# A change to a kernel

A Trainium2 kernel in raw Bass. Each change is traced through the code before it is run; then its result is given, and at the end why.

## The inputs

The reference program's inputs, by name, type and shape:

~~~text
L0_attn_x: float32 [2, 2048, 256]
L0_attn_Wq: float32 [256, 256]
L0_attn_bq: float32 [256]
L0_attn_Wk: float32 [256, 256]
L0_attn_bk: float32 [256]
L0_attn_Wv: float32 [256, 256]
L0_attn_bv: float32 [256]
L0_attn_Wo: float32 [256, 256]
L0_attn_bo: float32 [256]
L0_ffn_gate_w: float32 [8, 256]
L0_ffn_wg: float32 [8, 128, 256]
L0_ffn_wu: float32 [8, 128, 256]
L0_ffn_wd: float32 [8, 256, 128]
L0_ffn_sg: float32 [128, 256]
L0_ffn_su: float32 [128, 256]
L0_ffn_sd: float32 [256, 128]
~~~

## The kernel

This version passes the check below.

~~~python
from contextlib import ExitStack
from itertools import chain
import numpy as np
import concourse.bass as bass
from concourse import mybir
from concourse.alu_op_type import AluOpType as ALU
ACT = mybir.ActivationFunctionType
AX = mybir.AxisListType
F32 = mybir.dt.float32
BF16 = mybir.dt.bfloat16
U32 = mybir.dt.uint32
F32R = mybir.dt.float32r
P = 128
BATCH, SEQ, DIM = 2, 2048, 256
HEADS, DH = 16, 16
EXPERTS, INTER = 8, 128
ALL_EXPERTS = EXPERTS + 1
TILES = SEQ // P
BLOCK = 512
BLOCKS = SEQ // BLOCK
TPB = BLOCK // P
CHUNKS = DIM // P
GROUP = 4
GROUPS = HEADS // GROUP
PARTS = 3
QK = 2 * DIM
Q_PARTS = (0, 0, 1, 1, 0, 2)
K_PARTS = (0, 1, 0, 1, 2, 0)
SLOT_ROWS = DH * len(Q_PARTS)
SCORE_ROWS = SLOT_ROWS + PARTS
V_STRIDE = DH + 1
COL_TILE = 32
V_COLS = (HEADS - 1) * V_STRIDE + COL_TILE
ALL_TILES = BATCH * TILES
ALL_BLOCKS = BATCH * BLOCKS
ALL_GROUPS = BATCH * GROUPS
BANK = 512
BANKS = 8
SCORE_BANKS = 3
MAX_BANKS = 4
SHIFT_LAG = 8
REDUCE_COST = 120
EPS = 1e-5
SOFTMAX_SCALE = 1.0 / (DH * HEADS) ** 0.5
MASKED = -1e30
PROJ_AHEAD = 6
MAX_PER_TILE = 5
MAX_PER_DRAIN = 10
MAX_PACE = 0.97
ONES_COLS = 256
ONES_ROWS = GROUP * SEQ // ONES_COLS
STACKS = 3
class Stage:
    def __init__(self, ctx, nc, name, step=1):
        self.sem = ctx.enter_context(nc.semaphore(name))
        self.step = step
        self.count = 0
    def done(self, instruction):
        self.count += self.step
        instruction.then_inc(self.sem, self.step)
        return self.sem, self.count
def wait(engine, *marks):
    for mark in marks:
        if mark is not None:
            engine.wait_ge(*mark)
def build_program(nc, t):
    with ExitStack() as ctx:
        e = Emitter(nc, t, ctx)
        with ExitStack() as early, ExitStack() as attention:
            late = ctx.enter_context(ExitStack())
            emit_attention(e, early, attention, late)
        e.experts.after_attention()
class Emitter:
    def __init__(self, nc, t, ctx):
        self.nc, self.t, self.ctx = nc, t, ctx
        self.stages = {}
        self.psum = ctx.enter_context(nc.psum_tensor("psum", [P, BANKS * BANK], F32))
        self.ident = self.sbuf("ident", [P, P])
        self.ident16 = self.sbuf("ident16", [P, P], BF16)
        self.tokens = self.sbuf("tokens", [P, ALL_TILES, DIM])
        self.b_out = self.sbuf("b_out", [P, DIM])
        self.eps = self.sbuf("eps", [P, 1])
        self.expert_ids = self.sbuf("expert_ids", [P, EXPERTS])
    def sbuf(self, name, shape, dtype=F32, room=None, side="left"):
        return (room or self.ctx).enter_context(self.nc.sbuf_tensor(name, shape, dtype, side=side))
    def bank(self, i, n=1):
        return self.psum[:, i * BANK:(i + n) * BANK]
    def stage(self, name):
        if name not in self.stages:
            self.stages[name] = Stage(self.ctx, self.nc, name)
        return self.stages[name]
    def dma_stage(self, name):
        if name not in self.stages:
            self.stages[name] = Stage(self.ctx, self.nc, name, 16)
        return self.stages[name]
def advance(work, steps=1):
    for _ in range(steps):
        next(work, None)
def emit_attention(e, early, attention, late):
    nc, t, bank, stage = e.nc, e.t, e.bank, e.stage
    pe, act, dve, pool, sp = nc.tensor, nc.scalar, nc.vector, nc.gpsimd, nc.sync
    def sbuf(name, shape, dtype=F32):
        return e.sbuf(name, shape, dtype, attention, "right")
    ones16 = sbuf("ones16", [ONES_ROWS, ONES_COLS], BF16)
    causal16 = sbuf("causal16", [P, P], BF16)
    probs = [sbuf(f"probs{i}", [P, BLOCK]) for i in range(2 * GROUP)]
    row_max = sbuf("row_max", [P, 2, TPB, GROUP, BLOCKS])
    shift = sbuf("shift", [P, TPB, GROUP])
    shift16 = sbuf("shift16", [P, TPB, PARTS, GROUP], BF16)
    shift_t = [sbuf(f"shift_t{i}", [PARTS * GROUP, BLOCK], BF16) for i in range(2)]
    recip = [sbuf(f"recip{i}", [P, TPB * GROUP]) for i in range(2)]
    o_t = [sbuf(f"o_t{i}", [P, BLOCK])[:] for i in range(2)]
    q_stack, k_stack = [None] * STACKS, [None] * STACKS
    def make_stack(i, room, side):
        q_stack[i] = e.sbuf(f"q_stack{i}", [P, GROUP, SEQ], BF16, room, side)
        k_stack[i] = e.sbuf(f"k_stack{i}", [P, GROUP, SEQ], BF16, room, side)
    v_aug = [e.sbuf("v_aug0", [P, TILES, V_COLS], F32, early, "left"), sbuf("v_aug1", [P, TILES, V_COLS])]
    make_stack(1, attention, "right")
    make_stack(0, early, "left")
    part_t = [stack[:].rearrange("p h n -> p (h n)")[:, 0:PARTS * 4 * BLOCK]
              .rearrange("p (n q) -> p n q", q=BLOCK) for stack in (q_stack[1], k_stack[1])]
    proj = ExitStack()
    w_qkv = e.sbuf("w_qkv", [P, CHUNKS, 3 * DIM], F32, proj)
    b_qkv = e.sbuf("b_qkv", [P, 3 * DIM], F32, proj)
    rot_cos = e.sbuf("rot_cos", [P, TILES, 2, DH], F32, proj)
    rot_sin = e.sbuf("rot_sin", [P, TILES, 2, DH], F32, proj)
    x_t = [e.sbuf(f"x_t{i}", [P, CHUNKS, BLOCK], F32, proj) for i in range(2)]
    work = e.tokens[:].rearrange("p n c -> p (n c)")
    qk_raw = [work[:, i * QK:(i + 1) * QK] for i in range(2)]
    qk_swap = [work[:, (2 + i) * QK:(3 + i) * QK] for i in range(2)]
    qk_rot = [work[:, (4 + i) * QK:(5 + i) * QK] for i in range(4)]
    part_at, part_room = 8 * QK, PARTS * QK // 2
    qk_part = [work[:, part_at + i * part_room:part_at + (i + 1) * part_room].bitcast(BF16)
               .rearrange("p (n c) -> p n c", n=PARTS) for i in range(4)]
    proj_in = None
    xt_in = [e.dma_stage(f"xt_in{i}") for i in range(2)]
    weights_in = e.dma_stage("weights_in")
    def load_x_t(blk):
        return xt_in[blk % 2].done(act.dma_start(
            x_t[blk % 2][:], t["x_t"][:, blk * BLOCK:(blk + 1) * BLOCK].rearrange("(c p) n -> p c n", p=P)))
    xt_marks = {}
    qk_in = e.dma_stage("w_qk_in")
    w_qk_in = [qk_in.done(queue.dma_start(w_qkv[:, c, 0:QK], t["w_qkv"][:, c, 0:QK]))
               for c, queue in enumerate((sp, act))][-1]
    xt_marks[0] = load_x_t(0)
    w_v_in = e.dma_stage("w_v_in").done(act.dma_start(w_qkv[:, :, QK:3 * DIM], t["w_qkv"][:, :, QK:3 * DIM]))
    for buf, name in ((b_qkv, "b_qkv"), (rot_cos, "rot_cos"), (rot_sin, "rot_sin"), (e.ident, "ident")):
        proj_in = weights_in.done(act.dma_start(buf[:], t[name]))
    xt_marks[1] = load_x_t(1)
    const_made = stage("const_made")
    ones_made = const_made.done(pool.memset(ones16[:], 1.0))
    zeros_made = const_made.done(pool.memset(causal16[:], 0.0))
    v_ones = [const_made.done(pool.memset(v[:], 1.0)) for v in v_aug]
    const_made.done(pool.memset(e.eps[:], EPS))
    for k in range(EXPERTS):
        const_made.done(pool.memset(e.expert_ids[:, k:k + 1], float(k)))
    wait(pool, zeros_made)
    e.consts = const_made.done(pool.affine_select(
        out=causal16[:], in_=causal16[:], pattern=[[-1, P]], compare_op=ALU.is_ge, fill=MASKED,
        base=0, channel_multiplier=1))
    wait(dve, proj_in)
    e.ident_made = stage("ident_cast").done(dve.tensor_copy(e.ident16[:], e.ident[:]))
    parts_out = [e.dma_stage(f"parts_out{i}") for i in range(2)]
    parts_dram = t["parts_dram"]
    qk_of, v_of, raw_of, bias_of, swap_of, rot_of, cast0_of, cast1_of, part_of, tr_of, evac_of = ({} for _ in range(11))
    left0_of = {}
    parts_written = []
    def project(i):
        blk, at = divmod(i, TPB)
        if at == 1 and blk >= 1 and blk + 1 < ALL_BLOCKS:
            wait(act, v_of[blk * TPB - 1])
            xt_marks[blk + 1] = load_x_t(blk + 1)
        wait(pe, xt_marks[blk], w_qk_in, raw_of.get(i - 1))
        lhs = [x_t[blk % 2][:, c, at * P:(at + 1) * P] for c in range(CHUNKS)]
        for c in range(CHUNKS):
            mm = pe.matmul(bank(0)[:, 0:QK], lhs[c], w_qkv[:, c, 0:QK], start=(c == 0), stop=(c == CHUNKS - 1))
        qk_of[i] = stage("pe_qk").done(mm)
        wait(pe, w_v_in, bias_of.get(i - 1))
        for c in range(CHUNKS):
            mm = pe.matmul(bank(1)[:, 0:DIM], lhs[c], w_qkv[:, c, QK:QK + DIM],
                           start=(c == 0), stop=(c == CHUNKS - 1))
        v_of[i] = stage("pe_v").done(mm)
    def add_bias(i):
        raw, swp, rot = qk_raw[i % 2], qk_swap[i % 2], qk_rot[i % 4]
        wait(dve, qk_of[i], swap_of.get(i - 2))
        raw_of[i] = stage("dve_bias").done(dve.tensor_tensor(raw, bank(0)[:, 0:QK], b_qkv[:, 0:QK], ALU.add))
        wait(dve, v_of[i])
        bias_of[i] = stage("dve_bias").done(dve.tensor_tensor(
            v_aug[i // TILES][:, i % TILES, 0:HEADS * V_STRIDE].rearrange("p (h d) -> p h d", h=HEADS)[:, :, 0:DH],
            bank(1)[:, 0:DIM].rearrange("p (h d) -> p h d", h=HEADS),
            b_qkv[:, QK:QK + DIM].rearrange("p (h d) -> p h d", h=HEADS), ALU.add))
        wait(pool, raw_of[i], rot_of.get(i - 2), part_of.get(i - 4))
        pool.tensor_tensor(
            rot.rearrange("p (a h d) -> p a h d", a=2, h=HEADS),
            raw.rearrange("p (a h d) -> p a h d", a=2, h=HEADS),
            rot_cos[:, i % TILES, :, :].unsqueeze(2).to_broadcast([P, 2, HEADS, DH]), ALU.mult)
        pair = "p (a h f e) -> p a h f e"
        raw5 = raw.rearrange(pair, a=2, h=HEADS, e=2)
        swp5 = swp.rearrange(pair, a=2, h=HEADS, e=2)
        sin4 = rot_sin[:, i % TILES, :, :].rearrange("p a (f e) -> p a f e", e=2)
        for k in range(2):
            op = pool.tensor_tensor(
                swp5[:, :, :, :, k], raw5[:, :, :, :, 1 - k],
                sin4[:, :, :, k].unsqueeze(2).to_broadcast([P, 2, HEADS, DH // 2]), ALU.mult)
        swap_of[i] = stage("pool_rot").done(op)
    def rotate(i):
        rot, part = qk_rot[i % 4], qk_part[i % 4]
        wait(dve, swap_of[i])
        rot_of[i] = stage("dve_rot").done(dve.tensor_tensor(rot, rot, qk_swap[i % 2], ALU.add))
        wait(act, rot_of[i], tr_of.get(i - 4))
        cast0_of[i] = stage("act_part").done(act.copy(part[:, 0, :], rot))
    def split(i):
        rot, part = qk_rot[i % 4], qk_part[i % 4]
        wait(dve, cast0_of[i])
        left0_of[i] = stage("dve_left").done(dve.tensor_tensor(rot, rot, part[:, 0, :], ALU.subtract))
        wait(act, left0_of[i])
        cast1_of[i] = stage("act_part").done(act.copy(part[:, 1, :], rot))
    def split_last(i):
        wait(dve, cast1_of[i])
        part_of[i] = stage("dve_part").done(dve.tensor_tensor(
            qk_part[i % 4][:, 2, :], qk_rot[i % 4], qk_part[i % 4][:, 1, :], ALU.subtract))
    def transpose_parts(i):
        blk, at = divmod(i, TPB)
        wait(pe, part_of[i], evac_of.get(i - 1))
        tb = bank(2, 2).bitcast(BF16)
        part = qk_part[i % 4]
        for n in range(PARTS * 4):
            tr = pe.transpose(tb[:, n * P:(n + 1) * P], part[:, n // 4, (n % 4) * P:(n % 4 + 1) * P],
                              e.ident16[:])
        tr_of[i] = stage("pe_part_t").done(tr)
        wait(act, tr_of[i])
        if at == 0 and blk >= 2:
            wait(act, parts_written[blk - 2])
        evac_of[i] = stage("act_part_t").done(act.copy(
            part_t[blk % 2][:, :, at * P:(at + 1) * P],
            tb[:, 0:PARTS * 4 * P].rearrange("p (n q) -> p n q", q=P)))
        if at == TPB - 1:
            wait(sp, evac_of[i])
            parts_written.append(parts_out[blk % 2].done(sp.dma_start(
                parts_dram[:, :, blk * BLOCK:(blk + 1) * BLOCK].rearrange("n p q -> p n q"),
                part_t[blk % 2])))
    pipeline = ((0, project), (4, transpose_parts), (0, add_bias), (1, rotate), (2, split), (3, split_last))
    drain = 4
    def projection_step(i):
        for lag, work_on in pipeline:
            if 0 <= i - lag < ALL_TILES:
                work_on(i - lag)
    stack_in = [e.dma_stage(f"stack_in{i}") for i in range(STACKS)]
    stack_free = {}
    stacks = {}
    def load_stack(n, written):
        b, g = divmod(n, GROUPS)
        half = n % STACKS
        wait(sp, *written, *stack_free.get(n - STACKS, ()))
        tok = slice(b * SEQ, (b + 1) * SEQ)
        row0 = g * GROUP * DH
        for dst, which, order in ((k_stack[half], 1, K_PARTS), (q_stack[half], 0, Q_PARTS)):
            for slot, part in enumerate(order):
                src = parts_dram[part * 4 + which * CHUNKS + row0 // P, row0 % P:row0 % P + GROUP * DH, tok]
                mark = stack_in[half].done(sp.dma_start(
                    dst[slot * DH:(slot + 1) * DH, :, :], src.rearrange("(h d) n -> d h n", d=DH)))
        for row in range(SLOT_ROWS, SCORE_ROWS):
            mark = stack_in[half].done(sp.dma_start(
                k_stack[half][row:row + 1, :, :].rearrange("r h (a c) -> r (h a) c", c=ONES_COLS), ones16[:]))
        stacks[n] = mark
    max_read = []
    shift_in = [e.dma_stage(f"shift_in{i}") for i in range(2)]
    shift_read, shift_rows = {}, {}
    def max_unit():
        turn = len(max_read)
        if turn >= MAX_BANKS:
            wait(pe, max_read[turn - MAX_BANKS])
        return bank(4 + turn % MAX_BANKS)
    def before(n, qb, back):
        return divmod(n * BLOCKS + qb - back, BLOCKS)
    def find_maxima(n, qb):
        qs, ks = q_stack[n % STACKS], k_stack[n % STACKS]
        if qb == 0:
            wait(pe, stacks[n], e.consts)
        found = row_max[:, qb % 2, :, :, :]
        for a in range(TPB):
            i = qb * TPB + a
            for j in range(GROUP):
                for kb in range(qb + 1):
                    unit = max_unit()
                    width = BLOCK if kb < qb else (a + 1) * P
                    if kb == qb:
                        pe.matmul(unit[:, width - P:width], e.ident16[:], causal16[:],
                                  start=True, stop=False, skip_group_check=True)
                    mm = pe.matmul(unit[:, 0:width], qs[0:SLOT_ROWS, j, i * P:(i + 1) * P],
                                   ks[0:SLOT_ROWS, j, kb * BLOCK:kb * BLOCK + width],
                                   start=kb < qb, stop=True, skip_group_check=True)
                    wait(dve, stage("pe_max").done(mm))
                    max_read.append(stage("dve_max").done(dve.tensor_reduce(
                        found[:, a, j, kb:kb + 1], unit[:, 0:width], AX.X, ALU.max)))
                    yield width + REDUCE_COST
        wait(dve, max_read[-1])
        made = stage("dve_shift").done(dve.tensor_reduce(
            shift[:], found[:, :, :, 0:qb + 1], AX.X, ALU.max, negate=True))
        wait(dve, made, shift_read.get(before(n, qb, 1)))
        for part in range(PARTS):
            made = stage("dve_shift").done(dve.tensor_copy(shift16[:, :, part, :], shift[:]))
            if part < PARTS - 1:
                wait(dve, made)
                wait(dve, stage("dve_shift").done(dve.tensor_tensor(
                    shift[:], shift[:], shift16[:, :, part, :], ALU.subtract)))
        split_of[n, qb] = made
        yield BLOCK
    split_of = {}
    def make_shift_rows(n, qb):
        unit = max_unit()
        wait(pe, split_of[n, qb])
        tb = unit.bitcast(BF16)[0:PARTS * GROUP, 0:BLOCK]
        for a in range(TPB):
            tr = pe.transpose(tb[:, a * P:(a + 1) * P], shift16[:, a, :, :], e.ident16[:])
        shift_read[n, qb] = stage("pe_shift_t").done(tr)
        rows = shift_t[qb % 2]
        wait(act, shift_read[n, qb], shift_rows.get(before(n, qb, 2)))
        copied = stage("act_shift_t").done(act.copy(rows[:], tb))
        max_read.append(copied)
        wait(sp, copied)
        for part in range(PARTS):
            shift_rows[n, qb] = shift_in[qb % 2].done(sp.dma_start(
                q_stack[n % STACKS][SLOT_ROWS + part:SLOT_ROWS + part + 1, :, qb * BLOCK:(qb + 1) * BLOCK],
                rows[part * GROUP:(part + 1) * GROUP, :]))
    def all_maxima():
        last = None
        for n in range(ALL_GROUPS):
            for qb in range(BLOCKS):
                for product_at, cost in enumerate(find_maxima(n, qb)):
                    if product_at == SHIFT_LAG and last is not None:
                        make_shift_rows(*last)
                        cost += BLOCK
                    yield cost
                last = (n, qb)
        make_shift_rows(*last)
        yield BLOCK
    unit_free = []
    exp_of, probs_read = {}, {}
    o_copied = []
    norm_of = []
    def next_unit():
        u = len(unit_free)
        if u >= SCORE_BANKS:
            wait(pe, unit_free[u - SCORE_BANKS])
        return bank(u % SCORE_BANKS)
    def attend(n, qb, kt, step):
        off = max(0, kt * P - qb * BLOCK)
        first, last = kt == (qb + 1) * TPB - 1, kt == 0
        b, g = divmod(n, GROUPS)
        for j in range(GROUP):
            wait(pe, *exp_of[step, j])
        if first and o_copied:
            wait(pe, o_copied[-1])
        for j in range(GROUP):
            col = (g * GROUP + j) * V_STRIDE
            mm = pe.matmul(bank(3)[j * COL_TILE:(j + 1) * COL_TILE, off:BLOCK],
                           v_aug[b][:, kt, col:col + COL_TILE],
                           probs[step % 2 * GROUP + j][:, off:BLOCK],
                           start=first, stop=last, skip_group_check=True)
        probs_read[step] = stage("pe_attn").done(mm)
        if last:
            turn = len(o_copied)
            wait(act, probs_read[step])
            if turn >= 2:
                wait(act, o_turned[turn - 2])
            o_copied.append(stage("act_o").done(act.copy(o_t[turn % 2], bank(3))))
    o_turned = []
    def turn_output(n, qb):
        b, g = divmod(n, GROUPS)
        turn = len(o_turned)
        unit = next_unit()
        wait(pe, o_copied[turn])
        for a in range(TPB):
            tr = pe.transpose(unit[:, a * P:(a + 1) * P], o_t[turn % 2][:, a * P:(a + 1) * P], e.ident[:])
        o_turned.append(stage("pe_o").done(tr))
        wait(dve, o_turned[turn])
        heads = unit.rearrange("p (n d) -> p n d", d=COL_TILE)
        rc = recip[turn % 2]
        wait(dve, stage("dve_norm").done(dve.reciprocal(rc[:], heads[:, :, DH])))
        tile0 = b * TILES + qb * TPB
        norm_of.append(stage("dve_norm").done(dve.tensor_tensor(
            e.tokens[:, tile0:tile0 + TPB, g * GROUP * DH:(g + 1) * GROUP * DH]
            .rearrange("p n (h d) -> p n h d", d=DH),
            heads[:, :, 0:DH].rearrange("p (n h) d -> p n h d", n=TPB),
            rc[:].rearrange("p (n h) -> p n h", n=TPB).unsqueeze(3).to_broadcast([P, TPB, GROUP, DH]),
            ALU.mult)))
        unit_free.append(norm_of[-1])
    steps = [(n, qb, kt) for n in range(ALL_GROUPS) for qb in range(BLOCKS)
             for kt in reversed(range((qb + 1) * TPB))]
    steps_of_group = len(steps) // ALL_GROUPS
    def score(step, side_work):
        n, qb, kt = steps[step]
        off = max(0, kt * P - qb * BLOCK)
        qs, ks = q_stack[n % STACKS], k_stack[n % STACKS]
        for j in range(GROUP):
            unit = next_unit()
            mm = pe.matmul(unit[:, off:BLOCK], ks[0:SCORE_ROWS, j, kt * P:(kt + 1) * P],
                           qs[0:SCORE_ROWS, j, qb * BLOCK + off:(qb + 1) * BLOCK], start=True, stop=True)
            scored = stage("pe_score").done(mm)
            pr = probs[step % 2 * GROUP + j]
            wait(act, scored, probs_read.get(step - 2))
            exp_done = stage("act_exp").done(act.activation(
                pr[:, off:BLOCK], unit[:, off:BLOCK], ACT.Exp, scale=SOFTMAX_SCALE))
            unit_free.append(exp_done)
            exp_of[step, j] = (exp_done,)
            if kt >= qb * TPB:
                wait(pool, exp_done)
                exp_of[step, j] = (stage("pool_causal").done(pool.affine_select(
                    out=pr[:, off:off + P], in_=pr[:, off:off + P], pattern=[[1, P]],
                    compare_op=ALU.is_ge, fill=0.0, base=0, channel_multiplier=-1)),)
            side_work(BLOCK - off)
        return scored
    wait(pe, proj_in, e.ident_made)
    wait(dve, v_ones[0])
    wait(pool, proj_in)
    for i in range(TILES + drain):
        projection_step(i)
    wait(sp, ones_made)
    load_stack(0, parts_written[-2:])
    maxima = all_maxima()
    for i in range(TILES + drain, ALL_TILES + drain):
        projection_step(i)
        if i >= TILES + drain + PROJ_AHEAD:
            advance(maxima, MAX_PER_TILE if i < ALL_TILES else MAX_PER_DRAIN)
    projected = (bias_of[ALL_TILES - 1], evac_of[ALL_TILES - 1], part_of[ALL_TILES - 1])
    load_stack(1, parts_written[-2:])
    proj.close()
    make_stack(2, early, "left")
    wait(pe, *projected)
    wait(sp, *projected)
    load_stack(2, ())
    slots = [BLOCK - max(0, kt * P - qb * BLOCK) for _, qb, kt in steps for _ in range(GROUP)]
    group_cost = (GROUP * sum((i + 1) * P + (i // TPB + 1) * REDUCE_COST for i in range(TILES))
                  + 2 * BLOCKS * BLOCK)
    pace = MAX_PACE * group_cost * ALL_GROUPS / sum(slots[:steps_of_group * GROUP * (ALL_GROUPS - 1)])
    owed = 0.0
    side = maxima
    def side_work(columns):
        nonlocal owed
        owed += columns * pace
        while owed > 0:
            owed -= next(side, BLOCK)
    for step, (n, qb, kt) in enumerate(steps):
        if step % steps_of_group == 0:
            if 0 < n < ALL_GROUPS - STACKS + 1:
                load_stack(n + STACKS - 1, ())
            if n == ALL_GROUPS - 1:
                while (n, BLOCKS - 1) not in shift_rows:
                    next(maxima)
                early.close()
                e.experts = ExpertLayer(e, late, stack_free[n - 1])
                side = e.experts.beside_attention()
                pace = e.experts.cost_beside_attention() / sum(slots[-steps_of_group * GROUP:])
        if kt == (qb + 1) * TPB - 1:
            while (n, qb) not in shift_rows:
                next(maxima)
            wait(pe, shift_rows[n, qb])
        scored = score(step, side_work)
        if step >= 1:
            attend(*steps[step - 1], step - 1)
            if len(o_turned) < len(o_copied) and step >= 2 and steps[step - 2][2] == 0:
                turn_output(*steps[step - 2][:2])
        if step % steps_of_group == steps_of_group - 1:
            stack_free[n] = (scored,)
    attend(*steps[-1], len(steps) - 1)
    turn_output(*steps[-1][:2])
    for _ in side:
        pass
    e.attended = (norm_of[-1], probs_read[len(steps) - 1], exp_of[len(steps) - 1, GROUP - 1][0])
def product(pe, out, lhs, rhs, start=True, stop=True):
    pe.matmul(out, lhs[0], rhs[0], start=start, stop=False)
    pe.matmul(out, lhs[0], rhs[1], start=False, stop=False)
    return pe.matmul(out, lhs[1], rhs[0], start=False, stop=stop)
class ExpertLayer:
    WEIGHTS = (("w_out", (CHUNKS, DIM)), ("w_router", (CHUNKS, EXPERTS)),
               ("w_gate", (CHUNKS, ALL_EXPERTS * INTER)), ("w_up", (CHUNKS, ALL_EXPERTS * INTER)),
               ("w_down", (ALL_EXPERTS, DIM)))
    PIECE = ALL_EXPERTS * INTER
    def __init__(self, e, room, room_free):
        self.e, self.room = e, room
        self.x_res = [self.sbuf(f"x_res{i}", [P, TPB, DIM]) for i in range(2)]
        self.high, self.low, self.ready = {}, {}, {}
        for name, shape in self.WEIGHTS:
            self.high[name] = self.sbuf(name + "_high", [P, *shape], F32R)
            self.low[name] = self.sbuf(name + "_low", [P, *shape], F32R)
        self.raw = [self.sbuf(f"w_raw{i}", [P, self.PIECE]) for i in range(2)]
        self.attn_high = [self.sbuf(f"attn_high{i}", [P, CHUNKS, P], F32R) for i in range(2)]
        self.attn_low = [self.sbuf(f"attn_low{i}", [P, CHUNKS, P], F32R) for i in range(2)]
        self.stats = self.sbuf("stats", [P, ALL_TILES, 6])
        self.mean_var = self.sbuf("mean_var", [P, ALL_TILES, 2])
        self.rstd = self.sbuf("rstd", [P, ALL_TILES])
        self.x1_high = [self.sbuf("x1_high0", [P, CHUNKS, BLOCK], F32R)]
        self.x1_low = [self.sbuf("x1_low0", [P, CHUNKS, BLOCK], F32R)]
        self.small = {name: self.sbuf("router_" + name, [P, TPB, EXPERTS], U32 if name == "top_at" else F32)
                      for name in ("score", "top", "top_at", "top_atf", "pick", "pick2")}
        self.row_stat = self.sbuf("row_stat", [P, TPB])
        self.combine = [self.sbuf(f"combine{i}", [P, TPB, EXPERTS]) for i in range(2)]
        self.turned_of, self.high_of, self.low_of, self.res_of, self.out_of = {}, {}, {}, {}, {}
        self.biased_of, self.x_marks, self.known_of, self.ln1_of = {}, {}, {}, {}
        self.combined_of, self.x1_of, self.bank7_read = {}, {}, None
        self.h_of, self.low_h_of, self.silu_of, self.up_of, self.down_of, self.y_of = {}, {}, {}, {}, {}, {}
        self.x_in = [e.dma_stage(f"x_in{i}") for i in range(2)]
        self.raw_in = [e.dma_stage(f"w_raw_in{i}") for i in range(2)]
        for engine in (e.nc.sync, e.nc.vector, e.nc.scalar, e.nc.gpsimd):
            wait(engine, *room_free)
        self.b_out_in = e.dma_stage("b_out_in").done(e.nc.sync.dma_start(e.b_out[:], e.t["b_out"]))
        self.load_x(0)
        self.load_x(1)
    def sbuf(self, name, shape, dtype=F32):
        return self.e.sbuf(name, shape, dtype, self.room)
    def load_x(self, blk):
        e = self.e
        self.x_marks[blk] = self.x_in[blk % 2].done(e.nc.sync.dma_start(
            self.x_res[blk % 2][:],
            e.t["x"][blk * BLOCK:(blk + 1) * BLOCK, :].rearrange("(n p) c -> p n c", p=P)))
    def split_weights(self):
        e, dve, sp = self.e, self.e.nc.vector, self.e.nc.sync
        pieces = []
        for name, (n, m) in self.WEIGHTS:
            flat = [buf[:].rearrange("p n m -> p (n m)") for buf in (self.high[name], self.low[name])]
            src = e.t[name].rearrange("p n m -> p (n m)")
            for at in range(0, n * m, self.PIECE):
                cols = slice(at, min(at + self.PIECE, n * m))
                pieces.append((name, src[:, cols], flat[0][:, cols], flat[1][:, cols], cols.stop - at))
        done, loaded = [], []
        def load(k):
            if k < len(pieces):
                if k >= 2:
                    wait(sp, done[k - 2])
                loaded.append(self.raw_in[k % 2].done(
                    sp.dma_start(self.raw[k % 2][:, 0:pieces[k][4]], pieces[k][1])))
        load(0)
        load(1)
        for k, (name, _, high, low, width) in enumerate(pieces):
            raw = self.raw[k % 2][:, 0:width]
            wait(dve, loaded[k])
            wait(dve, e.stage("dve_w_high").done(dve.tensor_copy(high, raw)))
            done.append(e.stage("dve_w_low").done(dve.tensor_tensor(low, raw, high, ALU.subtract)))
            self.ready[name] = done[k]
            load(k + 2)
            yield 0
    def turn_attention(self, i, rounder, adder):
        e, pe, act, dve = self.e, self.e.nc.tensor, self.e.nc.scalar, self.e.nc.vector
        blk, at = divmod(i, TPB)
        buf = i % 2
        if at == 0 and blk >= 2:
            wait(e.nc.sync, self.res_of[(blk - 1) * TPB - 1])
            self.load_x(blk)
        wait(adder, self.x_marks[blk], self.b_out_in)
        name = "dve_bias" if adder is dve else "pool_bias"
        self.biased_of[i] = e.stage(name).done(adder.tensor_tensor(
            self.x_res[blk % 2][:, at, :], self.x_res[blk % 2][:, at, :], e.b_out[:], ALU.add))
        wait(pe, self.bank7_read)
        for c in range(CHUNKS):
            tr = pe.transpose(e.bank(7)[:, c * P:(c + 1) * P], e.tokens[:, i, c * P:(c + 1) * P], e.ident[:])
        turned = e.stage("pe_attn_t").done(tr)
        src = e.bank(7)[:, 0:DIM].rearrange("p (c q) -> p c q", c=CHUNKS)
        wait(rounder, turned, self.out_of.get(i - 2))
        if rounder is dve:
            rounded = e.stage("dve_attn_high").done(dve.tensor_copy(self.attn_high[buf][:], src))
        else:
            rounded = e.stage("act_attn_high").done(act.copy(self.attn_high[buf][:], src))
        wait(dve, rounded, self.out_of.get(i - 2))
        self.bank7_read = self.low_of[i] = e.stage("dve_attn_low").done(
            dve.tensor_tensor(self.attn_low[buf][:], src, self.attn_high[buf][:], ALU.subtract))
    def output_product(self, i):
        e, pe, dve = self.e, self.e.nc.tensor, self.e.nc.vector
        blk, at = divmod(i, TPB)
        buf = i % 2
        wait(pe, self.low_of[i], self.res_of.get(i - 1), self.ready["w_out"])
        for c in range(CHUNKS):
            mm = product(pe, e.bank(6)[:, 0:DIM], (self.attn_high[buf][:, c, :], self.attn_low[buf][:, c, :]),
                         (self.high["w_out"][:, c, :], self.low["w_out"][:, c, :]), c == 0, c == CHUNKS - 1)
        self.out_of[i] = e.stage("pe_out").done(mm)
        wait(dve, self.out_of[i], self.biased_of[i])
        self.res_of[i] = e.stage("dve_res").done(dve.tensor_tensor(
            e.tokens[:, i, :], e.bank(6)[:, 0:DIM], self.x_res[blk % 2][:, at, :], ALU.add))
        wait(dve, self.res_of[i])
        self.statistics(i)
    def statistics(self, i):
        e, dve = self.e, self.e.nc.vector
        wait(dve, e.stage("dve_ln").done(dve.bn_stats(self.stats[:, i, :], e.tokens[:, i, :])))
        self.known_of[i] = e.stage("dve_ln").done(dve.bn_aggr(self.mean_var[:, i, :], self.stats[:, i, :]))
    def inverse_deviation(self, first, n):
        e, act, dve = self.e, self.e.nc.scalar, self.e.nc.vector
        tiles = slice(first, first + n)
        wait(act, self.known_of[first + n - 1], e.consts)
        root = e.stage("act_sqrt").done(act.activation(self.rstd[:, tiles], self.mean_var[:, tiles, 1], ACT.Sqrt,
                                                       bias=e.eps[:]))
        wait(dve, root)
        wait(dve, e.stage("dve_ln").done(dve.reciprocal(self.rstd[:, tiles], self.rstd[:, tiles])))
    def normalise(self, i):
        e = self.e
        return e.stage("dve_ln").done(e.nc.vector.tensor_scalar(
            e.tokens[:, i, :], e.tokens[:, i, :], self.mean_var[:, i, 0:1], self.rstd[:, i:i + 1],
            ALU.subtract, ALU.mult))
    def attention_to_x1(self, first, n, rounder, adder, at_once):
        for i in range(first, first + n + 1):
            if i < first + n:
                self.turn_attention(i, rounder, adder)
                yield DIM
            if i > first:
                self.output_product(i - 1)
                yield PARTS * CHUNKS * DIM
                if (i - first) % at_once == 0:
                    self.inverse_deviation(i - at_once, at_once)
                    for k in range(i - at_once, i):
                        self.ln1_of[k] = self.normalise(k)
                    yield 0
    def prepare(self, blk):
        e, bank = self.e, self.e.bank
        pe, act, dve = e.nc.tensor, e.nc.scalar, e.nc.vector
        half = blk % 2
        x1_high, x1_low = self.x1_high[half], self.x1_low[half]
        if blk >= 2:
            last_read = self.up_of[(blk - 1) * ALL_EXPERTS - 1]
            wait(act, last_read)
            wait(dve, last_read)
        for a in range(TPB):
            i = blk * TPB + a
            wait(pe, self.ln1_of[i], self.bank7_read)
            for c in range(CHUNKS):
                tr = pe.transpose(bank(7)[:, c * P:(c + 1) * P], e.tokens[:, i, c * P:(c + 1) * P], e.ident[:])
            wait(act, e.stage("pe_x1_t").done(tr))
            src = bank(7)[:, 0:DIM].rearrange("p (c q) -> p c q", c=CHUNKS)
            rounded = e.stage("act_x1_high").done(act.copy(x1_high[:, :, a * P:(a + 1) * P], src))
            wait(dve, rounded)
            self.bank7_read = self.x1_of[i] = e.stage("dve_x1_low").done(dve.tensor_tensor(
                x1_low[:, :, a * P:(a + 1) * P], src, x1_high[:, :, a * P:(a + 1) * P], ALU.subtract))
            yield DIM
        logits = bank(7)[:, 0:TPB * EXPERTS].rearrange("p (n k) -> p n k", k=EXPERTS)
        wait(pe, self.bank7_read, self.ready["w_router"])
        for a in range(TPB):
            for c in range(CHUNKS):
                at = slice(a * P, (a + 1) * P)
                mm = product(pe, logits[:, a, :], (x1_high[:, c, at], x1_low[:, c, at]),
                             (self.high["w_router"][:, c, :], self.low["w_router"][:, c, :]),
                             c == 0, c == CHUNKS - 1)
        scored = e.stage("pe_router").done(mm)
        def over_experts(ap):
            return ap.unsqueeze(2).to_broadcast([P, TPB, EXPERTS])
        r = e.stage("dve_router")
        v = {name: buf[:] for name, buf in self.small.items()}
        total = self.row_stat[:]
        wait(dve, scored)
        wait(dve, r.done(dve.tensor_reduce(total, logits, AX.X, ALU.max)))
        self.bank7_read = r.done(dve.tensor_tensor(v["score"], logits, over_experts(total), ALU.subtract))
        wait(act, self.bank7_read)
        powers = e.stage("act_router").done(act.activation(v["score"], v["score"], ACT.Exp))
        yield BLOCK
        wait(dve, powers)
        wait(dve, r.done(dve.tensor_reduce(total, v["score"], AX.X, ALU.add)))
        wait(dve, r.done(dve.reciprocal(total, total)))
        wait(dve, r.done(dve.tensor_tensor(v["score"], v["score"], over_experts(total), ALU.mult)))
        yield 0
        for a in range(TPB):
            m = r.done(dve.max(v["top"][:, a, :], v["score"][:, a, :]))
        wait(dve, m)
        for a in range(TPB):
            m = r.done(dve.max_index(v["top_at"][:, a, :], v["top"][:, a, :], v["score"][:, a, :]))
        wait(dve, m)
        yield 0
        wait(dve, r.done(dve.tensor_copy(v["top_atf"], v["top_at"])))
        ids = e.expert_ids[:].unsqueeze(1).to_broadcast([P, TPB, EXPERTS])
        wait(dve, e.consts)
        for k, dst in ((0, v["pick"]), (1, v["pick2"])):
            m = r.done(dve.tensor_tensor(dst, ids, over_experts(v["top_atf"][:, :, k]), ALU.is_equal))
        wait(dve, m)
        wait(dve, r.done(dve.tensor_tensor(v["pick"], v["pick"], v["pick2"], ALU.add)))
        self.combined_of[blk] = r.done(dve.tensor_tensor(self.combine[half][:], v["pick"], v["score"], ALU.mult))
        yield 0
    def gate_up(self, n):
        e, bank, high, low = self.e, self.e.bank, self.high, self.low
        pe, act, dve, pool = e.nc.tensor, e.nc.scalar, e.nc.vector, e.nc.gpsimd
        blk, k = self.jobs[n]
        buf, half = n % 2, blk % 2
        cols = slice(k * INTER, (k + 1) * INTER)
        wait(pe, self.h_of.get(n - 2), self.x1_of[blk * TPB + TPB - 1])
        for dst, name in ((bank(buf), "w_gate"), (bank(2 + buf), "w_up")):
            wait(pe, self.ready[name])
            for c in range(CHUNKS):
                mm = product(pe, dst, (high[name][:, c, cols], low[name][:, c, cols]),
                             (self.x1_high[half][:, c, :], self.x1_low[half][:, c, :]),
                             c == 0, c == CHUNKS - 1)
            if name == "w_gate":
                wait(act, e.stage("pe_gate").done(mm), self.h_of.get(n - 2))
                self.silu_of[n] = e.stage("act_silu").done(
                    act.activation(self.silu[buf][:], bank(buf), ACT.Silu))
        self.up_of[n] = e.stage("pe_up").done(mm)
        wait(dve, self.up_of[n], self.silu_of[n], self.low_h_of.get(n - 2))
        self.h_of[n] = e.stage("dve_h").done(dve.tensor_tensor(
            self.hidden[buf][:], bank(2 + buf), self.silu[buf][:], ALU.mult))
        wait(act, self.h_of[n], self.down_of.get(n - 2))
        rounded = e.stage("act_h_high").done(act.copy(self.hid_high[buf][:], self.hidden[buf][:]))
        wait(pool, rounded, self.down_of.get(n - 2))
        self.low_h_of[n] = e.stage("pool_h_low").done(pool.tensor_tensor(
            self.hid_low[buf][:], self.hidden[buf][:], self.hid_high[buf][:], ALU.subtract))
    def down(self, n):
        e, pe, dve, tokens = self.e, self.e.nc.tensor, self.e.nc.vector, self.e.tokens
        blk, k = self.jobs[n]
        buf = n % 2
        wait(pe, self.low_h_of[n], self.ready["w_down"])
        for pair in range(TPB // 2):
            wait(pe, self.y_of.get((n - 1, pair)))
            for a in range(2):
                at = slice((pair * 2 + a) * P, (pair * 2 + a + 1) * P)
                mm = product(pe, e.bank(4 + pair)[:, a * DIM:(a + 1) * DIM],
                             (self.hid_high[buf][:, at], self.hid_low[buf][:, at]),
                             (self.high["w_down"][:, k, :], self.low["w_down"][:, k, :]))
            self.down_of[n] = e.stage("pe_down").done(mm)
            wait(dve, self.down_of[n], self.y_of.get((n - 1, pair)))
            if k == 1:
                wait(dve, self.combined_of[blk])
            for a in range(2):
                i = blk * TPB + pair * 2 + a
                y = e.bank(4 + pair)[:, a * DIM:(a + 1) * DIM]
                if k == 0:
                    op = dve.tensor_tensor(tokens[:, i, :], y, tokens[:, i, :], ALU.add)
                else:
                    op = dve.scalar_tensor_tensor(
                        out=tokens[:, i, :], in0=y,
                        scalar=self.combine[blk % 2][:, pair * 2 + a, k - 1:k],
                        in1=tokens[:, i, :], op0=ALU.mult, op1=ALU.add)
            self.y_of[n, pair] = e.stage("dve_y").done(op)
    def finish(self, blk):
        e, dve, sp = self.e, self.e.nc.vector, self.e.nc.sync
        first = blk * TPB
        wait(dve, self.y_of[(blk + 1) * ALL_EXPERTS - 1, TPB // 2 - 1])
        for i in range(first, first + TPB):
            self.statistics(i)
            yield 0
        self.inverse_deviation(first, TPB)
        for i in range(first, first + TPB):
            m = self.normalise(i)
        wait(sp, m)
        self.stores.append(e.dma_stage(f"y_out{blk}").done(sp.dma_start(
            e.t["out"][blk * BLOCK:(blk + 1) * BLOCK, :].rearrange("(n p) c -> p n c", p=P),
            e.tokens[:, first:first + TPB, :])))
        yield 0
    def beside_attention(self):
        dve = self.e.nc.vector
        weights = self.split_weights()
        advance(weights, 2)
        tiles = self.attention_to_x1(0, TILES, dve, dve, TILES)
        for cost in tiles:
            yield cost
            advance(weights)
        advance(weights, 99)
        yield from self.prepare(0)
    def cost_beside_attention(self):
        return TILES * (DIM + PARTS * CHUNKS * DIM) + TPB * DIM + BLOCK
    def after_attention(self):
        e = self.e
        pe, act, dve, pool, sp = e.nc.tensor, e.nc.scalar, e.nc.vector, e.nc.gpsimd, e.nc.sync
        self.x1_high.append(self.sbuf("x1_high1", [P, CHUNKS, BLOCK], F32R))
        self.x1_low.append(self.sbuf("x1_low1", [P, CHUNKS, BLOCK], F32R))
        self.silu = [self.sbuf(f"silu{i}", [P, BLOCK]) for i in range(2)]
        self.hidden = [self.sbuf(f"hidden{i}", [P, BLOCK]) for i in range(2)]
        self.hid_high = [self.sbuf(f"hid_high{i}", [P, BLOCK], F32R) for i in range(2)]
        self.hid_low = [self.sbuf(f"hid_low{i}", [P, BLOCK], F32R) for i in range(2)]
        self.stores = []
        for engine in (pe, act, dve, pool, sp):
            wait(engine, *e.attended)
        def chores_after(finished):
            if finished >= 0:
                yield from self.finish(finished)
            if finished + 2 < ALL_BLOCKS:
                yield from self.prepare(finished + 2)
        rest = self.attention_to_x1(TILES, TILES, act, pool, TPB)
        self.jobs = [(blk, k) for blk in range(ALL_BLOCKS) for k in range(ALL_EXPERTS)]
        chores = chores_after(-1)
        for n, (blk, k) in enumerate(self.jobs):
            if k == 0 and blk:
                advance(chores, 99)
            if blk + 2 < ALL_BLOCKS and k == ALL_EXPERTS - 1:
                while blk + 2 >= BLOCKS and (blk + 3) * TPB - 1 not in self.ln1_of:
                    advance(rest)
            self.gate_up(n)
            advance(chores)
            if n >= 1:
                self.down(n - 1)
                if k == 0:
                    chores = chores_after(blk - 1)
                advance(chores)
            advance(rest)
        self.down(len(self.jobs) - 1)
        advance(self.finish(ALL_BLOCKS - 1), 99)
        wait(sp, *self.stores)
def rotation_tables():
    f = np.float32
    pos = np.arange(SEQ, dtype=f)
    inv_freq = (f(1.0) / f(10000.0) ** (np.arange(0, DH, 2, dtype=f) / f(DH))).astype(f)
    freqs = np.repeat(pos[:, None] * inv_freq[None, :], 2, axis=-1)
    cos, sin = np.cos(freqs), np.sin(freqs)
    base = (np.arange(0, DH, 2, dtype=f) + f(0.4 * DH)) / f(1.4 * DH)
    power = (pos - f(SEQ // 2)) / f(512.0)
    scale = base[None, :] ** power[:, None]
    scale = np.concatenate((scale, scale), axis=-1).astype(f)
    sign = np.where(np.arange(DH) % 2 == 0, f(-1.0), f(1.0))[None, :]
    both = np.stack((scale, f(1.0) / scale), axis=1)
    cos_t, sin_t = cos[:, None, :] * both, (sin * sign)[:, None, :] * both
    def tiled(a):
        return np.ascontiguousarray(a.reshape(TILES, P, 2, DH).transpose(1, 0, 2, 3).astype(f))
    return tiled(cos_t), tiled(sin_t)
def kernel(L0_attn_x, L0_attn_Wq, L0_attn_bq, L0_attn_Wk, L0_attn_bk, L0_attn_Wv, L0_attn_bv,
           L0_attn_Wo, L0_attn_bo, L0_ffn_gate_w, L0_ffn_wg, L0_ffn_wu, L0_ffn_wd, L0_ffn_sg,
           L0_ffn_su, L0_ffn_sd):
    import concourse.bacc as bacc
    from concourse.bass_utils import run_bass_kernel_spmd
    def chunked(w):
        return w.reshape(-1, P, w.shape[-1]).transpose(1, 0, 2)
    def rows(v):
        return np.broadcast_to(v[None, :], (P, v.shape[0]))
    x = np.asarray(L0_attn_x).reshape(BATCH * SEQ, DIM)
    w_qkv = np.concatenate([np.asarray(w).T for w in (L0_attn_Wq, L0_attn_Wv, L0_attn_Wk)], axis=1)
    b_qkv = np.concatenate([np.asarray(v) for v in (L0_attn_bq, L0_attn_bv, L0_attn_bk)])
    gate = np.concatenate([np.asarray(L0_ffn_sg)[None], np.asarray(L0_ffn_wg)]).reshape(-1, DIM).T
    up = np.concatenate([np.asarray(L0_ffn_su)[None], np.asarray(L0_ffn_wu)]).reshape(-1, DIM).T
    down = np.concatenate([np.asarray(L0_ffn_sd)[None], np.asarray(L0_ffn_wd)]).transpose(2, 0, 1)
    cos_t, sin_t = rotation_tables()
    arrays = {
        "x": x, "x_t": x.T, "w_qkv": chunked(w_qkv), "b_qkv": rows(b_qkv),
        "rot_cos": cos_t, "rot_sin": sin_t, "ident": np.eye(P, dtype=np.float32),
        "w_out": chunked(np.asarray(L0_attn_Wo).T), "b_out": rows(np.asarray(L0_attn_bo)),
        "w_router": chunked(np.asarray(L0_ffn_gate_w).T), "w_gate": chunked(gate),
        "w_up": chunked(up), "w_down": down,
    }
    arrays = {k: np.ascontiguousarray(v) for k, v in arrays.items()}
    nc = bacc.Bacc("TRN2", target_bir_lowering=False, num_devices=1)
    tensors = {k: nc.dram_tensor(k + "_dram", v.shape, mybir.dt.from_np(v.dtype), kind="ExternalInput").ap()
               for k, v in arrays.items()}
    tensors["parts_dram"] = nc.dram_tensor("parts_scratch", (PARTS * 4, P, BATCH * SEQ), BF16, kind="Internal").ap()
    tensors["out"] = nc.dram_tensor("out_dram", (BATCH * SEQ, DIM), F32, kind="ExternalOutput").ap()
    build_program(nc, tensors)
    result = run_bass_kernel_spmd(nc, [{k + "_dram": v for k, v in arrays.items()}], core_ids=[0])
    return result.results[0]["out_dram"].reshape(BATCH, SEQ, DIM)
~~~

## The check

Each version is built for the chip and then run in the instruction-level simulator with its race detector on. The run must end, and the outputs must be finite and agree with the reference within bounds. A version can fail by a data race, a semaphore race, a deadlock, NaN or inf, wrong values, a read of memory that it has not written, or a refusal by the build. The simulator fills memory that was never written with NaN and refuses most reads of bytes that still belong to an earlier tile. The race detector takes semaphore waits and drains, with what follows from them, as order. Queue order serves between TensorE's matmuls and transposes, except in the row-tile case below; on another engine it does not order a compute instruction's write after an earlier compute instruction's read, whatever the distance. It also counts as data races, when nothing orders them, two engines on one PSUM bank and 32-partition quadrant, reads included; two matmuls from different row tiles of one tiling mode into one bank and quadrant; and two Pool instructions in which different Q7 cores both read or both write the same 16 partitions, the cores being counted from each operand's start partition. A wait on an engine's compute instruction covers its earlier compute instructions. Most reads of SBUF or PSUM bytes last written under another tensor's name are refused, padding included.

## Change 1, to the kernel above

~~~diff
--- before.py
+++ after.py
@@ -44,9 +44,8 @@
 SOFTMAX_SCALE = 1.0 / (DH * HEADS) ** 0.5
 MASKED = -1e30
 PROJ_AHEAD = 6
-MAX_PER_TILE = 5
-MAX_PER_DRAIN = 10
-MAX_PACE = 0.97
+MAX_SHARE = 0.5
+SIDE_PACE = 1.15
 ONES_COLS = 256
 ONES_ROWS = GROUP * SEQ // ONES_COLS
 STACKS = 3
@@ -184,7 +183,7 @@
         raw, swp, rot = qk_raw[i % 2], qk_swap[i % 2], qk_rot[i % 4]
         wait(dve, qk_of[i], swap_of.get(i - 2))
         raw_of[i] = stage("dve_bias").done(dve.tensor_tensor(raw, bank(0)[:, 0:QK], b_qkv[:, 0:QK], ALU.add))
-        wait(dve, v_of[i])
+        wait(dve, v_of[i], v_ones[i // TILES])
         bias_of[i] = stage("dve_bias").done(dve.tensor_tensor(
             v_aug[i // TILES][:, i % TILES, 0:HEADS * V_STRIDE].rearrange("p (h d) -> p h d", h=HEADS)[:, :, 0:DH],
             bank(1)[:, 0:DIM].rearrange("p (h d) -> p h d", h=HEADS),
@@ -241,10 +240,11 @@
                 part_t[blk % 2])))
     pipeline = ((0, project), (4, transpose_parts), (0, add_bias), (1, rotate), (2, split), (3, split_last))
     drain = 4
-    def projection_step(i):
+    def projection_step(i, side_work=lambda: None):
         for lag, work_on in pipeline:
             if 0 <= i - lag < ALL_TILES:
                 work_on(i - lag)
+            side_work()
     stack_in = [e.dma_stage(f"stack_in{i}") for i in range(STACKS)]
     stack_free = {}
     stacks = {}
@@ -412,17 +412,18 @@
             side_work(BLOCK - off)
         return scored
     wait(pe, proj_in, e.ident_made)
-    wait(dve, v_ones[0])
     wait(pool, proj_in)
     for i in range(TILES + drain):
         projection_step(i)
     wait(sp, ones_made)
     load_stack(0, parts_written[-2:])
     maxima = all_maxima()
+    cost_done = 0
+    def find_maximum():
+        nonlocal cost_done
+        cost_done += next(maxima)
     for i in range(TILES + drain, ALL_TILES + drain):
-        projection_step(i)
-        if i >= TILES + drain + PROJ_AHEAD:
-            advance(maxima, MAX_PER_TILE if i < ALL_TILES else MAX_PER_DRAIN)
+        projection_step(i, find_maximum if i >= TILES + drain + PROJ_AHEAD else lambda: None)
     projected = (bias_of[ALL_TILES - 1], evac_of[ALL_TILES - 1], part_of[ALL_TILES - 1])
     load_stack(1, parts_written[-2:])
     proj.close()
@@ -433,7 +434,8 @@
     slots = [BLOCK - max(0, kt * P - qb * BLOCK) for _, qb, kt in steps for _ in range(GROUP)]
     group_cost = (GROUP * sum((i + 1) * P + (i // TPB + 1) * REDUCE_COST for i in range(TILES))
                   + 2 * BLOCKS * BLOCK)
-    pace = MAX_PACE * group_cost * ALL_GROUPS / sum(slots[:steps_of_group * GROUP * (ALL_GROUPS - 1)])
+    pace = (group_cost * (ALL_GROUPS - 1 + MAX_SHARE) - cost_done) / sum(
+        slots[:steps_of_group * GROUP * (ALL_GROUPS - 1)])
     owed = 0.0
     side = maxima
     def side_work(columns):
@@ -446,12 +448,13 @@
             if 0 < n < ALL_GROUPS - STACKS + 1:
                 load_stack(n + STACKS - 1, ())
             if n == ALL_GROUPS - 1:
-                while (n, BLOCKS - 1) not in shift_rows:
+                while (n, 0) not in shift_rows:
                     next(maxima)
                 early.close()
                 e.experts = ExpertLayer(e, late, stack_free[n - 1])
-                side = e.experts.beside_attention()
-                pace = e.experts.cost_beside_attention() / sum(slots[-steps_of_group * GROUP:])
+                side = chain(maxima, e.experts.beside_attention())
+                pace = SIDE_PACE * ((1 - MAX_SHARE) * group_cost + e.experts.cost_beside_attention()) / sum(
+                    slots[-steps_of_group * GROUP:])
         if kt == (qb + 1) * TPB - 1:
             while (n, qb) not in shift_rows:
                 next(maxima)
@@ -595,7 +598,7 @@
         return e.stage("dve_ln").done(e.nc.vector.tensor_scalar(
             e.tokens[:, i, :], e.tokens[:, i, :], self.mean_var[:, i, 0:1], self.rstd[:, i:i + 1],
             ALU.subtract, ALU.mult))
-    def attention_to_x1(self, first, n, rounder, adder, at_once):
+    def attention_to_x1(self, first, n, rounder, adder, at_once, pause=0):
         for i in range(first, first + n + 1):
             if i < first + n:
                 self.turn_attention(i, rounder, adder)
@@ -604,10 +607,13 @@
                 self.output_product(i - 1)
                 yield PARTS * CHUNKS * DIM
                 if (i - first) % at_once == 0:
+                    yield pause
                     self.inverse_deviation(i - at_once, at_once)
+                    yield pause
                     for k in range(i - at_once, i):
                         self.ln1_of[k] = self.normalise(k)
-                    yield 0
+                        if k % TPB == TPB - 1:
+                            yield pause
     def prepare(self, blk):
         e, bank = self.e, self.e.bank
         pe, act, dve = e.nc.tensor, e.nc.scalar, e.nc.vector
@@ -670,7 +676,7 @@
         wait(dve, r.done(dve.tensor_tensor(v["pick"], v["pick"], v["pick2"], ALU.add)))
         self.combined_of[blk] = r.done(dve.tensor_tensor(self.combine[half][:], v["pick"], v["score"], ALU.mult))
         yield 0
-    def gate_up(self, n):
+    def gate_up(self, n, side):
         e, bank, high, low = self.e, self.e.bank, self.high, self.low
         pe, act, dve, pool = e.nc.tensor, e.nc.scalar, e.nc.vector, e.nc.gpsimd
         blk, k = self.jobs[n]
@@ -688,6 +694,7 @@
                 self.silu_of[n] = e.stage("act_silu").done(
                     act.activation(self.silu[buf][:], bank(buf), ACT.Silu))
         self.up_of[n] = e.stage("pe_up").done(mm)
+        advance(side)
         wait(dve, self.up_of[n], self.silu_of[n], self.low_h_of.get(n - 2))
         self.h_of[n] = e.stage("dve_h").done(dve.tensor_tensor(
             self.hidden[buf][:], bank(2 + buf), self.silu[buf][:], ALU.mult))
@@ -742,14 +749,15 @@
         dve = self.e.nc.vector
         weights = self.split_weights()
         advance(weights, 2)
-        tiles = self.attention_to_x1(0, TILES, dve, dve, TILES)
+        tiles = self.attention_to_x1(0, TILES, dve, dve, TILES, 2 * BLOCK)
         for cost in tiles:
             yield cost
             advance(weights)
         advance(weights, 99)
-        yield from self.prepare(0)
+        for cost in self.prepare(0):
+            yield max(cost, BLOCK)
     def cost_beside_attention(self):
-        return TILES * (DIM + PARTS * CHUNKS * DIM) + TPB * DIM + BLOCK
+        return TILES * (DIM + PARTS * CHUNKS * DIM) + (2 * (2 + BLOCKS) + 2 * TPB) * BLOCK
     def after_attention(self):
         e = self.e
         pe, act, dve, pool, sp = e.nc.tensor, e.nc.scalar, e.nc.vector, e.nc.gpsimd, e.nc.sync
@@ -762,28 +770,23 @@
         self.stores = []
         for engine in (pe, act, dve, pool, sp):
             wait(engine, *e.attended)
-        def chores_after(finished):
-            if finished >= 0:
-                yield from self.finish(finished)
-            if finished + 2 < ALL_BLOCKS:
-                yield from self.prepare(finished + 2)
         rest = self.attention_to_x1(TILES, TILES, act, pool, TPB)
         self.jobs = [(blk, k) for blk in range(ALL_BLOCKS) for k in range(ALL_EXPERTS)]
-        chores = chores_after(-1)
+        finishing = iter(())
         for n, (blk, k) in enumerate(self.jobs):
-            if k == 0 and blk:
-                advance(chores, 99)
-            if blk + 2 < ALL_BLOCKS and k == ALL_EXPERTS - 1:
-                while blk + 2 >= BLOCKS and (blk + 3) * TPB - 1 not in self.ln1_of:
+            if k == 0 and blk + 1 < ALL_BLOCKS:
+                while (blk + 2) * TPB - 1 not in self.ln1_of:
                     advance(rest)
-            self.gate_up(n)
-            advance(chores)
+                preparing = self.prepare(blk + 1)
+            advance(preparing)
+            self.gate_up(n, rest)
             if n >= 1:
                 self.down(n - 1)
                 if k == 0:
-                    chores = chores_after(blk - 1)
-                advance(chores)
-            advance(rest)
+                    finishing = self.finish(blk - 1)
+                advance(finishing)
+        for _ in chain(rest, preparing, finishing):
+            pass
         self.down(len(self.jobs) - 1)
         advance(self.finish(ALL_BLOCKS - 1), 99)
         wait(sp, *self.stores)
~~~

### Trace

1. The hunks, in order.
 - Constants: `MAX_PER_TILE`, `MAX_PER_DRAIN` and `MAX_PACE` go; `MAX_SHARE = 0.5` and `SIDE_PACE = 1.15` come.
 - `add_bias`: DVE waits on `v_ones[i // TILES]`; the single `wait(dve, v_ones[0])` goes.
 - `projection_step`: calls side work after each of 6 stages, so maxima products (banks 4..7) interleave there.
 - `pace`: now leaves half of group 7's maxima for group 7 itself.
 - Group 7 start: forces only `(7, 0)`, closes `early`, sets `side = chain(maxima, beside_attention())`.
 - `attention_to_x1`: pauses and yields between normalisations.
 - `gate_up`: takes `side` and advances it before the DVE product.
 - `beside_attention` costs are changed.
 - `after_attention`: `chores` becomes `preparing`/`finishing`, with `prepare(blk + 1)` one block ahead.

2. `v_ones`. `v_aug[0]` for i<16 waits on its own memset and `v_aug[1]` for i>=16 on its own. Each `bias_of` write now follows the memset of its buffer. Sound, and stricter than the old line.

3. Projection. Projection uses banks 0, 1 and 2-3; `max_unit` returns banks 4..7. For i=26..35 there are 10 trips of 6 calls, 60 products. That is 17 yields of qb 0, 33 of qb 1 and 10 of qb 2, all group 0, whose stack was loaded after step 19. `shift16` reuse is held by `shift_read`. No bank is shared.

4. Does closing `early` free something the remaining maxima need? `early` holds `v_aug0` and stacks 0 and 2. Group 7 uses 7 % 3 = 1, made in `attention` on the right. Group 6 is stack 0, whose last score is `stack_free[6]`, and `wait(engine, *room_free)` puts SP, DVE, ACT and Pool behind it. PE is in order, so earlier reads are covered. The last attend of group 6 reads `v_aug[1]`, which stays. The space is safe.

5. Costs. `group_cost` = 4·(17408 + 4800) + 4096 = 92928. The slots of a group total 69632 columns. The 60 early products cost about 30000, so `pace` is about (696960 − 30000)/487424 = 1.37. In group 0 the forced `next(maxima)` calls at qb 2 and qb 3 put the maxima about 11000 ahead. At the start of group 7 some 35000 of cost remains. `stacks[7]` is loaded at n=5, before the maxima reach group 7 (about 6.6 groups at n=6), so no key is missing.

6. The pace in group 7: the expert cost is 28672 + 10240 = 38912, and pace = 1.15·(46464 + 38912)/69632 = 1.41. The remaining maxima run out after about 25000 columns. qb 0 and 1 take 18432 and qb 2 ends at 39936. So the maxima end inside qb 2, after its narrow diagonal slots, where each `side_work(512)` adds about 722. Even without the forced lead they would end near 33000, also in qb 2. The `wait(pe, shift_rows[7, 3])` stands at the start of qb 3 and comes later.

7. Which bank does the last maximum unit use? A group has 16·(1+2+3+4) = 160 products and 4 calls of `make_shift_rows`, 164 turns; eight groups make 1312. The last turn is 1311, and 1311 % 4 = 3, hence bank 7. It is `make_shift_rows(7, 3)`: PE transposes into bank 7 and ACT reads it with `act.copy(rows[:], tb)`, whose mark goes to `max_read`.

8. What follows in the chain? `yield BLOCK`, then `beside_attention`. Its first trip runs two weight pieces (DVE and SP only), then `turn_attention(0, ...)`: `wait(pe, self.bank7_read)` followed by `pe.transpose(e.bank(7)[:, ...])`. `bank7_read` was set to `None` in `__init__`, and `wait` skips `None`. `max_unit`, which would wait on an older reader, is not used here.

9. Does another PE wait cover the ACT copy? `split_of[7, 3]` covers all the DVE reductions, so bank 6 and DVE's reads are closed. It does not cover ACT, whose copy comes after it. Let r > 0 be the debt when the shift rows are emitted. If r > 512 the expert transposes come in the same `side_work` call, with no PE wait between. Otherwise debt is r − 512 > −512, and the next call adds about 722, so they come one score later.

10. That one score calls `next_unit`, which waits on `unit_free[u - 3]`. With the copy emitted after the exp of unit u, the score of u+1 waits on the exp of u−2, which ACT ran before the copy. An `attend` in between waits on exps of the preceding step, also issued before the copy. Three further units would be needed for coverage. `turn_output` runs two steps after a qb's end, and its PE wait on an earlier `o_copied` precedes the copy too. So nothing orders PE's write of bank 7 after ACT's read.

11. Why was this closed before? With `MAX_PACE` and the early products, the maxima ran out before group 7 and many scores, each waiting on later exps, came between. The new chain removes that distance. The Trainium skill's PSUM page states that a TensorE write and a ScalarE read of one bank and quadrant need a semaphore guard; the copy reads partitions 0..11 and the transposes write 0..127, so quadrant 0 is shared.

12. The remaining places. `prepare(blk + 1)` yields 8 times and is advanced 9 times per block, so `x1_of` and `combined_of` exist before the next block. `prepare(2)` starts at job 9 and needs `up_of[8]`, already recorded. `x1_high[1]` exists before `prepare(1)`. `rest` advancing inside `gate_up` puts output work on bank 6 and attention turns on bank 7, linked by `bank7_read` and `res_of`; the gate and up banks are 0..3. The `ln1_of` loop terminates, since `rest` covers tiles 16..31. No deadlock appears.

13. Weighing: the build should go through and attention up to group 7 is ordered. The riskiest place is the hand-over of bank 7 from the last shift copy on ACT to the first expert transpose on PE. By the costs it holds no guard on any placement in qb 2. The forecast is a data race on PSUM bank 7.

Verdict before the run: it fails with a data race (chance of passing: 8 in 100).

### Result

The version failed with a data race.

~~~text
PsumBankConflict: PSUM bank conflict (core 0): Activation READ(psum) and the earlier PE WRITE(psum) both use PSUM bank 7, partitions 0-31, and nothing orders them: the earlier instruction is PE instruction #4927 and engine Activation is only synchronized with PE instructions through #4925.
Prior Instruction I-18012 :  PE Matmult out=[dt.float32@psum_set+3712:[[4096, 128], [1, 128]]] in=[dt.float32@ident_set:[[128, 128], [1, 128]], dt.float32@tokens_set+128:[[8192, 128], [1, 128]]] start_tensor_calc=True stop_tensor_calc=True is_transpose=True tile_size=(128, 128) tile_position=(0, 0)  update:S[pe_attn_t]++1
Current Instruction I-17989 : ACT TensorCopy wait:S[shift_in1]>=720 out=[dt.bfloat16@shift_t1_set:[[512, 12], [1, 512]]] in=[dt.bfloat16@psum_set+7168:[[8192, 12], [1, 512]]]  update:S[act_shift_t]++1
~~~

## Trying a fix

Steps 7 to 10 found it: Activation's read is the copy of `make_shift_rows(7, 3)` (`shift_in1` 720 marks (7, 1)); PE #4927 is tile 0's second transpose into bank 7, with `bank7_read` still `None`. That transpose has to wait on the copy's mark, `max_read[-1]`.

~~~diff
--- before.py
+++ after.py
@@ -453,5 +453,5 @@
                 early.close()
                 e.experts = ExpertLayer(e, late, stack_free[n - 1])
-                side = chain(maxima, e.experts.beside_attention())
+                side = chain(maxima, e.experts.beside_attention(max_read))
                 pace = SIDE_PACE * ((1 - MAX_SHARE) * group_cost + e.experts.cost_beside_attention()) / sum(
                     slots[-steps_of_group * GROUP:])
@@ -746,5 +746,6 @@
             e.tokens[:, first:first + TPB, :])))
         yield 0
-    def beside_attention(self):
+    def beside_attention(self, max_read):
+        self.bank7_read = max_read[-1]
         dve = self.e.nc.vector
         weights = self.split_weights()
~~~

The generator body starts only after `maxima` is exhausted, so `max_read[-1]` is the ACT copy of (7, 3), and PE waits for it before the first expert transpose. The mark is already emitted, so no cycle arises. Bank 6's last reader, on DVE, is covered by `split_of[7, 3]`. What remains is a fault behind this one, in the reordered expert loop; its bank 7 and `combine` hand-overs look ordered. Chance of passing: 88 in 100.

The patched version passed the check.

The run confirms that the mark `max_read[-1]`, taken when `beside_attention` starts, orders bank 7; the patched version was not run on a chip. The patch cures the fault and keeps the chain. It gives up only the overlap of tile 0's transposes, and of the PE work queued behind them, with the last shift copy. Bank 6's reader was already covered, and the run shows no other place that needs mending. The expert reordering passed with the rest and was not tested alone.

## Why change 1 failed

The deciding rule, from the Trainium skill's PSUM page: a TensorE write and a ScalarE read of one bank and quadrant need an order between them that semaphore waits give. Here the two also share bytes: the copy reads words 0 to 255 of bank 7 on partitions 0 to 11, and the two transposes of tile 0 write them, so a copy that comes after the transposes reads their output. By that page a chip could be harmed too: if the two accesses meet in time, it raises a collision error and the read mostly gets wrong data.

The trace in hindsight. The forecast before the run of change 1 was right. Steps 7 to 9 decided it: bank 7, the `None` guard and the uncovered ACT copy.

Step 3, "60 products", and step 5, "60 early products": these are 60 yields, 58 of them products and two the closing yields of qb 0 and qb 1, at a cost of about 31400. Step 5, "about 11000 ahead": the forced calls take about 2700 and 7200, so about 10000, and some 36500 of cost remains; with that, the maxima of step 6 run out after about 25900 columns, still inside qb 2. Step 10, "Three further units would be needed", holds only when they are counted after unit u+1: u+3 still waits on the exp of u, issued before the copy, and u+4 is the first to wait on an exp issued after it.

Step 9 left open whether a score comes between; ACT was synchronized with PE two instructions short of the `c = 1` transpose, so likely none does. Step 12's expert reordering passed unchanged in the patched version.

To carry over. When a change chains one PSUM user directly behind another, list the last access, read or write, of every other engine to each shared bank and quadrant, and find the wait, direct or through other waits, that holds the new first access. An initial mark of `None` guards nothing by itself, and score-to-exp waits protect only once enough scores lie between.
